# A change to a kernel

A Trainium2 kernel in Tile for eight cores. Each change is traced through the code before it is run; then its result is given, and at the end why.

## The inputs

From the reference program:

~~~python
kernel_name = 'mk_macaron_d1_jaxref_r4_bab598'
_drawn_inputs = setup_float32
def setup_float32(seed: int=0):
    np.random.seed(seed)
    _w = jnp.asarray
    def _L0_attn_setup():
        import jax, jax.numpy as jnp
        import numpy as np
        import math
        HIDDEN = 512
        NUM_HEADS = 16
        HEAD_SIZE = HIDDEN // NUM_HEADS
        BATCH = 2
        SEQ = 512
        key = jax.random.key(0)
        k_x, k_wq, k_bq, k_wo, k_bo = jax.random.split(key, 5)
        scale_in = 1.0 / math.sqrt(HIDDEN)
        return {'x': jax.random.normal(k_x, (BATCH, SEQ, HIDDEN), dtype=jnp.float32), 'Wqkv': jax.random.normal(k_wq, (HIDDEN, 3 * HIDDEN), dtype=jnp.float32) * scale_in, 'bqkv': jax.random.normal(k_bq, (3 * HIDDEN,), dtype=jnp.float32) * 0.01, 'Wo': jax.random.normal(k_wo, (HIDDEN, HIDDEN), dtype=jnp.float32) * scale_in, 'bo': jax.random.normal(k_bo, (HIDDEN,), dtype=jnp.float32) * 0.01}
    _L0_attn_in = _L0_attn_setup()
    def _L0_ffn_setup():
        import jax, jax.numpy as jnp
        import numpy as np
        B, S, D_IN, D_OUT = (4, 512, 512, 512)
        EPS = 1e-10
        key = jax.random.key(0)
        kx, kw, kb = jax.random.split(key, 3)
        x = jax.random.normal(kx, (B, S, D_IN), dtype=jnp.float32)
        weight = jax.random.normal(kw, (D_OUT, D_IN), dtype=jnp.float32) * 0.02
        bias = jax.random.normal(kb, (D_OUT,), dtype=jnp.float32) * 0.02
        return {'x': x, 'weight': weight, 'bias': bias}
    _L0_ffn_in = _L0_ffn_setup()
    _d = {'L0_attn_x': _L0_attn_in['x'], 'L0_attn_Wqkv': _L0_attn_in['Wqkv'], 'L0_attn_bqkv': _L0_attn_in['bqkv'], 'L0_attn_Wo': _L0_attn_in['Wo'], 'L0_attn_bo': _L0_attn_in['bo'], 'L0_ffn_weight': _L0_ffn_in['weight'], 'L0_ffn_bias': _L0_ffn_in['bias']}
    _x0 = _d['L0_attn_x']
    _d['L0_attn_x'] = jax.random.normal(jax.random.fold_in(jax.random.key(0), 1), (4, 1024, 512), dtype=_x0.dtype)
    del _x0
    return _d
def setup_float32(seed=0):
    import zlib
    import numpy as np
    out = dict(_drawn_inputs(seed))
    spreads = {}
    factors = {'L0_attn_bqkv': 5.845, 'L0_attn_bo': 5.996}
    for name, (base, spread) in spreads.items():
        noise = np.random.default_rng([zlib.crc32(name.encode()), seed]).standard_normal(out[name].shape)
        drawn = base * np.exp(spread * noise) if base else spread * noise
        out[name] = jnp.asarray(drawn.astype(out[name].dtype))
    for name, factor in factors.items():
        out[name] = (out[name] * factor).astype(out[name].dtype)
    return out
def setup_inputs():
    return {k: jnp.asarray(v).astype(jnp.bfloat16) for k, v in setup_float32(0).items()}
~~~

## The kernel

This version passes the check below. Lines that stand in the diff are not repeated here, as marked.

~~~python
import math
from concourse import bass, mybir
from concourse.libnrt import (
    PhysicalAddress,
    get_dma_mask_from_physical,
    logical_to_physical_core_id,
)
BF = mybir.dt.bfloat16
F32 = mybir.dt.float32
I32 = mybir.dt.int32
ACTF = mybir.ActivationFunctionType
ALU = mybir.AluOpType
AX = mybir.AxisListType
ENG = mybir.EngineType
D = 512
H = 16
HD = 32
VW = HD + 1
T = 4
LN_EPS = 1e-5
# ... lines 21 to 26 stand in the diff
    pa = PhysicalAddress.from_phys(phys)
    return pa, get_dma_mask_from_physical(arm.pa.phys, phys)
def kernel(tc, ins, outs):
    nc = tc.nc
    x_d = ins["L0_attn_x"]
    wqkv_d = ins["L0_attn_Wqkv"]
    bqkv_d = ins["L0_attn_bqkv"]
    wo_d = ins["L0_attn_Wo"]
    bo_d = ins["L0_attn_bo"]
    wf_d = ins["L0_ffn_weight"]
    bf_d = ins["L0_ffn_bias"]
    out_d = outs[0]
    with (
        tc.sbuf_pool(name="const", bufs=1) as cp,
        tc.sbuf_pool(name="work", bufs=2) as wp,
        tc.psum_pool(name="ps", bufs=2) as ps,
        tc.manual_schedule(engines={ENG.PE, ENG.Activation, ENG.DVE, ENG.Pool}),
    ):
        warm = cp.tile([128, 1], F32, name="warm")
        nc.vector.memset(warm[:], 0.0)
        ones_bf = cp.tile([128, D], BF, name="ones_bf")
        nc.vector.memset(ones_bf[:], 1.0)
        ones_f = cp.tile([128, 128], F32, name="ones_f")
        nc.vector.memset(ones_f[:], 1.0)
        wf = cp.tile([128, 4, D], BF, name="wf")
        for a in range(2):
            nc.scalar.dma_start(
                out=wf[:, 2 * a:2 * a + 2],
                in_=wf_d.rearrange("(a p) i -> p a i", p=128)[:, 2 * a:2 * a + 2],
            )
        nc.scalar.activation(warm[:], warm[:], ACTF.Exp)
        pid = nc.sync.partition_id()
        xs = cp.tile([128, T, D], BF, name="xs")
        xsrc = x_d.rearrange("(b) (t i g) d -> b g i t d", g=2, i=128)
        xmine = xsrc[bass.ds(pid // 2, 1), bass.ds(pid % 2, 1)].squeeze(0).squeeze(0)
        nc.sync.dma_start(out=xs[:, 0], in_=xmine[:, 0])
        nc.sync.dma_start(out=xs[:, 1:4], in_=xmine[:, 1:4])
        bfr = cp.tile([128, D], BF, name="bfr")
        nc.sync.dma_start(out=bfr[:], in_=bf_d[:].unsqueeze(0).broadcast_to([128, D]))
        wq = cp.tile([128, 4, 3 * D], BF, name="wq")
        wqv = wqkv_d.rearrange("(a p) n -> p a n", p=128)
        nc.sync.dma_start(out=wq[:, :, D:2 * D], in_=wqv[:, :, D:2 * D])
        bq12 = cp.tile([12, 128], BF, name="bq12")
        nc.sync.dma_start(out=bq12[:], in_=bqkv_d.rearrange("(f p) -> f p", p=128))
        for s in (2, 0):
            nc.sync.dma_start(out=wq[:, :, s * D:(s + 1) * D], in_=wqv[:, :, s * D:(s + 1) * D])
        bor = cp.tile([128, D], BF, name="bor")
        wo = cp.tile([128, 4, D], BF, name="wo")
        nc.sync.dma_start(out=wo[:], in_=wo_d.rearrange("(a p) n -> p a n", p=128))
        nc.sync.dma_start(out=bor[:], in_=bo_d[:].unsqueeze(0).broadcast_to([128, D]))
        ident = cp.tile([128, 128], BF, name="ident")
        nc.gpsimd.affine_select(
            out=ident[:], in_=ones_bf[:, 0:128], pattern=[[-1, 128]], compare_op=ALU.is_equal,
            fill=0.0, base=0, channel_multiplier=1,
        )
        masks = cp.tile([128, 2, 2, 64], BF, name="masks")
        for g in range(2):
            for lo, blk, own in ((0, 0, False), (64, 0, True), (0, 1, True), (64, 1, False)):
                nc.gpsimd.affine_select(
                    out=masks[lo:lo + 64, g, blk], in_=ones_bf[lo:lo + 64, 0:64],
                    pattern=[[1, 64]], compare_op=ALU.is_ge, fill=0.0,
                    base=0 if own else g - 1, channel_multiplier=-1,
                )
        ppid = nc.gpsimd.partition_id()
        mask = cp.tile([128, 1, 2, 64], BF, name="mask")
        nc.gpsimd.tensor_copy(out=mask[:], in_=masks[:, bass.ds(ppid % 2, 1)])
        kb = [cp.tile([128, 4, 4, 64], BF, name=f"kb{t}") for t in range(T)]
        vb = [cp.tile([128, 2, H, VW], BF, name=f"vb{t}") for t in range(T)]
        qz = [cp.tile([128, 4, 4, 128], BF, name=f"qz{t}") for t in range(T)]
        ga = [cp.tile([128, 8, D], BF, name=f"ga{t}") for t in range(T)]
        NPT = 4
        pts = [cp.tile([128, 2, 4, 128], BF, name=f"pt{i}") for i in range(NPT)]
        pds = [cp.tile([128, 64 + 1024], BF, name=f"pd{i}") for i in range(NPT)]
        def zero(ap):
            nc.gpsimd.memset(ap.bitcast(F32), 0.0)
        for t in range(T):
            nc.gpsimd.memset(vb[t][0:64, 0, :, HD:VW], 1.0)
            nc.gpsimd.memset(vb[t][64:128, 1, :, HD:VW], 1.0)
# ... lines 105 to 154 stand in the diff
                nc.tensor.matmul(dummy[:], lhsT=ones_bf[:, 0:128], rhs=ones_bf[:], start=True, stop=True)
        keep_warm(6)
        asum = cp.tile([128, 4], F32, name="asum")
        wr = cp.tile([128, 4, 4, 128], BF, name="wr")
        wtT = cp.tile([128, 4, D], BF, name="wtT")
        for a in range(4):
            tp = ps.tile([128, 4, 128], BF, name="tp", tag="mm")
            for i in range(4):
                nc.tensor.transpose(tp[:, i], wf[:, a, i * 128:(i + 1) * 128], ident[:])
            if a != 1:
                nc.vector.tensor_reduce(
                    out=asum[:, a:a + 1], in_=wf[:, a], axis=AX.X, op=ALU.add,
                    apply_absolute_value=True,
                )
            else:
# ... lines 170 to 179 stand in the diff
        inv_n = 1.0 / (D * D)
        nc.vector.tensor_scalar(thr[:, 0:1], scl[:], scalar1=0.5 * inv_n, scalar2=0.5 * W_EPS, op0=ALU.mult, op1=ALU.add)
        nc.vector.tensor_scalar(thr[:, 1:2], scl[:], scalar1=-0.5 * inv_n, scalar2=-0.5 * W_EPS, op0=ALU.mult, op1=ALU.add)
# ... lines 183 to 208 stand in the diff
            sems=3 * T,
        ) as cc:
            ksem, vsem, gsem = cc.sems[0:T], cc.sems[T:2 * T], cc.sems[2 * T:3 * T]
            def to_peer(sem, moves):
                inc = 0
                for arm in tc.SwitchCoreId([ENG.Pool]):
                    pa, mask_ = _target(arm, arm.logical % 8 ^ 1)
                    inc = mask_.bit_count() * len(moves)
                    for dst, src in moves:
                        cc.remote_dma(
                            dst, src, remote_sem=sem, pid=pa.pnc, routing_id=pa.rid,
                            dma_engine_mask=mask_,
# ... lines 221 to 392 stand in the diff
                    if arm.logical % 8 == 0:
                        nc.sync.dma_start(out=dst[:, 0, 0], in_=ob[:])
                        nc.sync.dma_start(out=dst[:, 0, 1], in_=ga[c][:, 1])
# ... lines 396 to 451 stand in the diff
~~~

## The check

Each version is built for the chip and then run in the instruction-level simulator with its race detector on. The run must end, and the outputs must be finite and agree with the reference within bounds. A version can fail by a data race, a semaphore race, a deadlock, NaN or inf, wrong values, a read of memory that it has not written, or a refusal by the build. The simulator fills memory that was never written with NaN and refuses most reads of bytes that still belong to an earlier tile. Tile gives a tile its slot at its first write; tiles of one tag take their slots in the order in which the code first writes them, while other ready work may be reordered; a deadlock over slots is found when the kernel is built.

## Change 1, to the kernel above

~~~diff
--- before.py
+++ after.py
@@ -21,6 +21,62 @@
 W_EPS = 1e-10
 def input_shard_spec():
     return {}
+class _Order:
+    def __init__(self, **slots):
+        self.free = {}
+        self.tasks = []
+        self.events = {}
+        self.slots = {k: [0.0] * n for k, n in slots.items()}
+    def add(self, prio, gen):
+        self.tasks.append([prio, len(self.tasks), gen, None, False])
+    def set(self, name, t):
+        self.events[name] = t
+    def release(self, name, t):
+        self.slots[name].append(t)
+    def _ask(self, task, value):
+        try:
+            task[3] = task[2].send(value)
+        except StopIteration:
+            task[4] = True
+    def run(self):
+        while True:
+            best = None
+            for task in list(self.tasks):
+                if task[4]:
+                    continue
+                if task[3] is None:
+                    self._ask(task, None)
+                while not task[4]:
+                    what = task[3][0]
+                    if what == "wait" and task[3][1] in self.events:
+                        self._ask(task, self.events[task[3][1]])
+                    else:
+                        break
+                if task[4] or task[3][0] == "wait":
+                    continue
+                if task[3][0] == "slot":
+                    have = self.slots[task[3][1]]
+                    if not have:
+                        continue
+                    key = (max(min(have), task[3][2]), task[0], task[1])
+                else:
+                    eng, cost, ready = task[3]
+                    key = (max(ready, self.free.get(eng, 0.0)), task[0], task[1])
+                if best is None or key < best[0]:
+                    best = key, task
+            if best is None:
+                break
+            key, task = best
+            if task[3][0] == "slot":
+                have = self.slots[task[3][1]]
+                have.remove(min(have))
+                self._ask(task, key[0])
+            else:
+                eng, cost, _ = task[3]
+                end = key[0] + cost
+                self.free[eng] = end
+                self._ask(task, end)
+        assert all(t[4] for t in self.tasks), [(t[0], t[3]) for t in self.tasks if not t[4]]
 def _target(arm, rank):
     base = arm.logical - arm.logical % 8
     phys = logical_to_physical_core_id(base + rank, arm.node_id_4, trn_type="TRN2")
@@ -105,50 +161,70 @@
         zero(qz[0][:].rearrange("p f r q -> p (f r q)"))
         for i in range(NPT):
             zero(pds[i][:, 0:512])
+        order = _Order(mm=2, sc=2, pv=1, pt=NPT, pd=NPT)
+        PE, ACT, DVE, POOL = "pe", "act", "dve", "pool"
+        HOP = 150
         act_copy, dve_copy = nc.scalar.copy, nc.vector.tensor_copy
-        def rsqrt(eng, var, tag):
+        def rsqrt(which, t, var, tag):
+            eng = nc.vector if which == DVE else nc.gpsimd
+            cost = [70, 70, 70, 190, 130, 190, 130] if which == DVE else [150] * 7
             v = wp.tile([128, 1], F32, name="rv" + tag)
             w = wp.tile([128, 1], F32, name="rw" + tag)
             y = [wp.tile([128, 1], F32, name=f"ry{i}" + tag) for i in range(3)]
             u = [wp.tile([128, 1], F32, name=f"ru{i}" + tag) for i in range(2)]
+            t = yield which, cost[0], t
             eng.tensor_scalar(v[:], var, scalar1=LN_EPS, scalar2=None, op0=ALU.add)
+            yield which, cost[1], t
             eng.tensor_scalar(w[:], var, scalar1=LN_EPS, scalar2=-0.5, op0=ALU.add, op1=ALU.mult)
-            yield
+            t = yield which, cost[2], t + 125
             eng.tensor_scalar(
                 y[0][:].bitcast(I32), v[:].bitcast(I32), scalar1=-0.5, scalar2=float(0x5F376908),
                 op0=ALU.mult, op1=ALU.add,
             )
-            yield
             for i, c in enumerate((1.5008789, 1.5000006)):
+                t = yield which, cost[3 + 2 * i], t + 125
                 eng.tensor_scalar(u[i][:], y[i][:], scalar1=y[i][:], scalar2=w[:], op0=ALU.mult, op1=ALU.mult)
-                yield
+                t = yield which, cost[4 + 2 * i], t + 125
                 eng.tensor_scalar(y[i + 1][:], u[i][:], scalar1=c, scalar2=y[i][:], op0=ALU.add, op1=ALU.mult)
-                yield
-            return y[2]
-        def normed(eng, src, tag):
+            return y[2], t
+        def normed(which, t, src, tag):
             st = wp.tile([128, 6], F32, name="st" + tag)
             mv = wp.tile([128, 2], F32, name="mv" + tag)
+            t = yield DVE, 602, t
             nc.vector.bn_stats(st[:], src)
-            yield
+            t = yield DVE, 75, t + 125
             nc.vector.bn_aggr(mv[:], st[:])
-            yield
-            rs = yield from rsqrt(eng, mv[:, 1:2], tag)
+            rs, t = yield from rsqrt(which, t + HOP, mv[:, 1:2], tag)
             z = wp.tile([128, D], BF, name="z" + tag)
+            t = yield DVE, 400, t + HOP
             nc.vector.tensor_scalar(z[:], src, scalar1=mv[:, 0:1], scalar2=rs[:], op0=ALU.subtract, op1=ALU.mult)
-            yield
-            return z
-        def transposed(z, tag, copy):
+            return z, t
+        def transposed(t, z, tag, split=False):
+            s = yield "slot", "mm", t + HOP
+            t = yield PE, 260, s
             tp = ps.tile([128, 4, 128], BF, name="tpz" + tag, tag="mm")
             for i in range(4):
                 nc.tensor.transpose(tp[:, i], z[:, i * 128:(i + 1) * 128], ident[:])
             zt = wp.tile([128, 4, 128], BF, name="zt" + tag)
-            copy(zt[:], tp[:])
-            return zt
-        def ffn(zt):
-            y = ps.tile([128, D], F32, name="y", tag="mm")
+            if split:
+                t1 = yield ACT, 265, t + HOP
+                act_copy(zt[:, 0:2], tp[:, 0:2])
+                t2 = yield DVE, 320, t + HOP
+                dve_copy(zt[:, 2:4], tp[:, 2:4])
+                t = max(t1, t2)
+            else:
+                t = yield ACT, 478, t + HOP
+                act_copy(zt[:], tp[:])
+            order.release("mm", t + HOP)
+            return zt, t
+        def product(t, lhsT, rhs, shape, name):
+            s = yield "slot", "mm", t + HOP
+            t = yield PE, 980, s
+            y = ps.tile(shape, F32, name=name, tag="mm")
+            flat = y[:] if len(shape) == 2 else y[:].rearrange("p h d -> p (h d)")
             for i in range(4):
-                nc.tensor.matmul(y[:], lhsT=zt[:, i], rhs=wtT[:, i], start=i == 0, stop=i == 3)
-            return y
+                nc.tensor.matmul(flat, lhsT=lhsT[:, i], rhs=rhs[:, i], start=i == 0, stop=i == 3)
+            return y, t
         dummy = ps.tile([128, D], F32, name="dummy", tag="sc")
         def keep_warm(n):
             for _ in range(n):
@@ -170,10 +246,11 @@
                 junk = wp.tile([128, D], BF, name="junk")
                 nc.scalar.activation(junk[:], wf[:, a], ACTF.Abs, accum_out=asum[:, a:a + 1])
             nc.scalar.copy(wr[:, :, a, :], tp[:])
-            keep_warm(2)
+            keep_warm(1)
+        keep_warm(2)
         tot_ps = ps.tile([128, 4], F32, name="mm")
         nc.tensor.matmul(tot_ps[:], lhsT=ones_f[:], rhs=asum[:], start=True, stop=True)
-        keep_warm(14)
+        keep_warm(16)
         scl = cp.tile([128, 1], F32, name="scl")
         nc.vector.tensor_reduce(out=scl[:], in_=tot_ps[:], axis=AX.X, op=ALU.add)
         thr = cp.tile([128, 3], F32, name="thr")
@@ -183,26 +260,35 @@
         nc.vector.tensor_scalar(thr[:, 2:3], scl[:], scalar1=0.5 * inv_n, scalar2=None, op0=ALU.mult)
         half = thr[:, 2:3]
         def ternary():
+            t = 0
             for i in range(4):
                 up = wp.tile([128, D], BF, name="up")
                 dn = wp.tile([128, D], BF, name="dn")
                 src = wr[:, i].rearrange("p a b -> p (a b)")
+                yield DVE, 263, t
                 nc.vector.tensor_scalar(up[:], src, scalar1=thr[:, 0:1], scalar2=None, op0=ALU.is_gt)
-                yield
+                t = yield DVE, 263, t
                 nc.vector.tensor_scalar(dn[:], src, scalar1=thr[:, 1:2], scalar2=None, op0=ALU.is_lt)
-                yield
+                t = yield DVE, 335, t + 125
                 nc.vector.tensor_tensor(wtT[:, i], up[:], dn[:], op=ALU.subtract)
-                yield
+                t -= 335
+            order.set("wt", t + 335 + HOP)
         hbf = cp.tile([128, D], F32, name="hbf")
         nc.gpsimd.tensor_scalar(hbf[:], bfr[:], scalar1=0.5, scalar2=None, op0=ALU.mult)
         xb = [cp.tile([128, D], F32, name=f"xb{t}") for t in range(T)]
-        for t in range(2):
-            nc.gpsimd.tensor_tensor(xb[t][:], xs[:, t], hbf[:], op=ALU.add)
         x1 = [cp.tile([128, D], F32, name=f"x1{t}") for t in range(T)]
         x1b = [cp.tile([128, D], F32, name=f"x1b{t}") for t in range(T)]
         bo2 = cp.tile([128, D], F32, name="bo2")
         bvb = cp.tile([128, 4, 128], BF, name="bvb")
         bq = cp.tile([128, 12], F32, name="bq")
+        def pool_early():
+            for t in range(T):
+                f = yield POOL, 1107, 0
+                nc.gpsimd.tensor_tensor(xb[t][:], xs[:, t], hbf[:], op=ALU.add)
+                order.set(f"xb{t}", f + HOP)
+            for t in range(1, T):
+                yield POOL, 1150, 0
+                zero(qz[t][:].rearrange("p f r q -> p (f r q)"))
         with tc.collective(
             replica_groups=[list(range(8))],
             shared_outs=[*(k[:] for k in kb), *(v[:] for v in vb), *(g[:] for g in ga)],
@@ -221,172 +307,232 @@
                         )
                 return inc
             def qkv_bias():
+                s = yield "slot", "mm", 3000
+                t = yield PE, 60, s
                 bp = ps.tile([128, 12], BF, name="bqp", tag="mm")
                 nc.tensor.transpose(bp[:], bq12[:], ident[0:12, 0:12])
+                t = yield DVE, 80, t + HOP
                 nc.vector.tensor_copy(bq[:], bp[:])
-            def out_bias():
+                order.release("mm", t + HOP)
+                order.set("bq", t)
+                t = yield POOL, 550, 9000
                 nc.gpsimd.tensor_copy(out=bvb[:], in_=bq[:, 8:12].unsqueeze(2).broadcast_to([128, 4, 128]))
-                bp = ps.tile([128, D], F32, name="bp", tag="mm")
-                for i in range(4):
-                    nc.tensor.matmul(bp[:], lhsT=bvb[:, i], rhs=wo[:, i], start=i == 0, stop=i == 3)
+                bp, t = yield from product(t, bvb, wo, [128, D], "bp")
+                t = yield DVE, 602, t + HOP
                 nc.vector.tensor_tensor(bo2[:], bp[:], bor[:], op=ALU.add)
-            def head(t):
-                early = t < 2
-                eng = nc.vector if early else nc.gpsimd
-                z = yield from normed(eng, xs[:, t], "a")
-                zt = transposed(z, "a", act_copy)
-                yield
-                y = ffn(zt)
-                nc.vector.scalar_tensor_tensor(x1[t][:], y[:], half, xb[t][:], op0=ALU.mult, op1=ALU.add)
-                yield
-                z = yield from normed(eng, x1[t][:], "b")
-                yield
-                zt = transposed(z, "b", act_copy)
-                yield
+                order.release("mm", t + HOP)
+                order.set("bo", t + HOP)
+            def head(i):
+                early = i < 2
+                z, t = yield from normed(DVE if early else POOL, 0, xs[:, i], "a")
+                zt, t = yield from transposed(t, z, "a")
+                w = yield "wait", "wt"
+                b = yield "wait", f"xb{i}"
+                y, t = yield from product(max(t, w), zt, wtT, [128, D], "y")
+                t = yield DVE, 663, max(b, t + HOP)
+                nc.vector.scalar_tensor_tensor(x1[i][:], y[:], half, xb[i][:], op0=ALU.mult, op1=ALU.add)
+                order.release("mm", t + HOP)
+                order.set(f"x1{i}", t + HOP)
+                z, t = yield from normed(DVE if early else POOL, t + 125, x1[i][:], "b")
+                zt, tz = yield from transposed(t, z, "b")
+                t = yield "slot", "mm", tz + HOP
                 kp = ps.tile([128, 4, 2, 64], F32, name="kp", tag="mm")
                 for f in range(4):
-                    for i in range(4):
+                    t = yield PE, 260, t
+                    for j in range(4):
                         nc.tensor.matmul(
                             kp[:, f].rearrange("p u c -> p (u c)"),
-                            lhsT=wq[:, i, D + f * 128:D + (f + 1) * 128], rhs=zt[:, i],
-                            start=i == 0, stop=i == 3,
+                            lhsT=wq[:, j, D + f * 128:D + (f + 1) * 128], rhs=zt[:, j],
+                            start=j == 0, stop=j == 3,
                         )
-                    yield
-                act_copy(kb[t][:, :, 0:4:3], kp[:])
-                kinc = to_peer(ksem[t], [(kb[t][:, f, p], kb[t][:, f, q]) for f in range(4) for p, q in ((1, 0), (2, 3))])
-                yield
-                vp = ps.tile([128, H, HD], F32, name="vp", tag="mm")
-                for i in range(4):
-                    nc.tensor.matmul(
-                        vp[:].rearrange("p h d -> p (h d)"), lhsT=zt[:, i], rhs=wq[:, i, 2 * D:3 * D],
-                        start=i == 0, stop=i == 3,
-                    )
-                yield
-                act_copy(vb[t][0:64, 0, :, 0:HD], vp[0:64])
-                dve_copy(vb[t][64:128, 1, :, 0:HD], vp[64:128])
-                vinc = to_peer(
-                    vsem[t],
-                    [(vb[t][64:128, 0], vb[t][0:64, 0]), (vb[t][0:64, 1], vb[t][64:128, 1])],
-                )
-                yield
-                if t == 0:
-                    qkv_bias()
+                t = yield ACT, 478, t + HOP
+                act_copy(kb[i][:, :, 0:4:3], kp[:])
+                order.release("mm", t + HOP)
+                order.add(0, exchange_k(i, t + HOP))
+                t = yield "slot", "mm", tz + HOP
                 qp = ps.tile([128, 4, 128], F32, name="qp", tag="mm")
                 for f in range(4):
-                    for i in range(4):
+                    t = yield PE, 260, t
+                    for j in range(4):
                         nc.tensor.matmul(
-                            qp[:, f], lhsT=wq[:, i, f * 128:(f + 1) * 128], rhs=zt[:, i],
-                            start=i == 0, stop=i == 3,
+                            qp[:, f], lhsT=wq[:, j, f * 128:(f + 1) * 128], rhs=zt[:, j],
+                            start=j == 0, stop=j == 3,
                         )
-                    yield
+                order.add(0, queries(i, qp, t + HOP))
+                vp, t = yield from product(tz, zt, wq[:, :, 2 * D:3 * D], [128, H, HD], "vp")
+                t1 = yield ACT, 478, t + HOP
+                act_copy(vb[i][0:64, 0, :, 0:HD], vp[0:64])
+                t2 = yield DVE, 598, t + HOP
+                dve_copy(vb[i][64:128, 1, :, 0:HD], vp[64:128])
+                t = max(t1, t2)
+                order.release("mm", t + HOP)
+                order.add(0, exchange_v(i, t + HOP))
+                yield "wait", "bo"
+                yield POOL, 1217, t
+                nc.gpsimd.tensor_tensor(x1b[i][:], x1[i][:], bo2[:], op=ALU.add)
+                order.set(f"x1b{i}", t + HOP)
+            def queries(i, qp, t):
+                b = yield "wait", "bq"
                 qb = wp.tile([128, 4, 128], BF, name="qb")
+                t = yield DVE, 602, max(t, b)
                 nc.vector.tensor_tensor(
                     qb[:], qp[:], bq[:, 0:4].unsqueeze(2).broadcast_to([128, 4, 128]), op=ALU.add,
                 )
-                yield
+                order.release("mm", t + HOP)
+                t += HOP
                 for r in range(4):
-                    eng.tensor_copy(out=qz[t][32 * r:32 * r + 32, :, r], in_=qb[32 * r:32 * r + 32])
-                    yield
-                cc.wait_inc(ksem[t], kinc, acquire=[kb[t][:, :, 1:3]])
-                cc.wait_inc(vsem[t], vinc, acquire=[vb[t][64:128, 0], vb[t][0:64, 1]])
-                if t == 0:
-                    out_bias()
-                if t + 2 < T:
-                    nc.gpsimd.tensor_tensor(xb[t + 2][:], xs[:, t + 2], hbf[:], op=ALU.add)
-                nc.gpsimd.tensor_tensor(x1b[t][:], x1[t][:], bo2[:], op=ALU.add)
-                if t + 1 < T:
-                    zero(qz[t + 1][:].rearrange("p f r q -> p (f r q)"))
-            pvs = {}
+                    if i < 2:
+                        f = yield DVE, 202, t
+                        nc.vector.tensor_copy(out=qz[i][32 * r:32 * r + 32, :, r], in_=qb[32 * r:32 * r + 32])
+                    else:
+                        f = yield POOL, 550, t
+                        nc.gpsimd.tensor_copy(out=qz[i][32 * r:32 * r + 32, :, r], in_=qb[32 * r:32 * r + 32])
+                order.set(f"q{i}", f + HOP)
+            def exchange_k(i, t):
+                t = yield POOL, 900, t
+                inc = to_peer(ksem[i], [(kb[i][:, f, p], kb[i][:, f, q]) for f in range(4) for p, q in ((1, 0), (2, 3))])
+                t = yield POOL, 100, t + 1800
+                cc.wait_inc(ksem[i], inc, acquire=[kb[i][:, :, 1:3]])
+                order.set(f"k{i}", t + HOP)
+            def exchange_v(i, t):
+                t = yield POOL, 700, t
+                inc = to_peer(
+                    vsem[i],
+                    [(vb[i][64:128, 0], vb[i][0:64, 0]), (vb[i][0:64, 1], vb[i][64:128, 1])],
+                )
+                t = yield POOL, 100, t + 1800
+                cc.wait_inc(vsem[i], inc, acquire=[vb[i][64:128, 0], vb[i][0:64, 1]])
+                order.set(f"v{i}", t + HOP)
+            steps = [(c, tt, f) for c in range(T) for tt in range(c + 1) for f in range(4)]
+            parts = [None] * len(steps)
             count = [0, 0]
-            def scores(step):
-                c, tt, f = step
-                dg = tt == c
-                sc = ps.tile([128, 2, 4, 128], F32, name="sc")
-                k = count[dg]
-                count[dg] += 1
-                lhs = [kb[tt][:, f, 2 * u:2 * u + 2, :].rearrange("p a b -> p (a b)") for u in range(2)]
-                if dg:
-                    half_sc = sc[:, 0, 0:2].rearrange("p a (b q) -> p (a b) q", b=2)
-                    nc.tensor.matmul(half_sc, lhsT=lhs[1], rhs=qz[c][:, f, :, 64:128], start=True, stop=True)
-                    nc.tensor.matmul(sc[:, 1], lhsT=lhs[0], rhs=qz[c][:, f], start=True, stop=True)
-                    pt = pds[k % NPT]
-                    v = pt[:, 64:1088].rearrange("p (b r q) -> p b r q", b=2, r=4)
-                    nc.scalar.activation(v[:, 0, :, 0:64], half_sc, ACTF.Exp, scale=1.0 / math.sqrt(HD))
-                    nc.scalar.activation(v[:, 1], sc[:, 1], ACTF.Exp, scale=1.0 / math.sqrt(HD))
-                else:
-                    for u in range(2):
-                        nc.tensor.matmul(sc[:, u], lhsT=lhs[u], rhs=qz[c][:, f], start=True, stop=True)
-                    pt = pts[k % NPT]
-                    nc.scalar.activation(pt[:], sc[:], ACTF.Exp, scale=1.0 / math.sqrt(HD))
-                return pt
-            def causal(step, pt):
-                if step[0] == step[1]:
-                    v = pt[:, 64:1088].rearrange("p (b r q) -> p b r q", b=2, r=4)[:, :, :, 0:64]
-                    nc.vector.tensor_tensor(
-                        v, v, mask[:, 0].unsqueeze(2).broadcast_to([128, 2, 4, 64]), op=ALU.mult,
-                    )
-            def values(step, pt, first):
-                c, tt, f = step
-                if first:
-                    pvs[c] = [ps.tile([128, 8, VW], F32, name=f"pv{b}", bufs=1) for b in range(2)], [True, True]
-                pv, fresh = pvs[c]
-                bank = f // 2
-                for r in range(4):
-                    h = 4 * f + r
-                    for u in range(2):
-                        if tt == c:
-                            o = 576 + 128 * r if u == 0 else 128 * r
-                            lhs = pt[:, o:o + 128]
-                        else:
-                            lhs = pt[:, u, r]
-                        nc.tensor.matmul(
-                            pv[bank][:, h % 8, :], lhsT=lhs, rhs=vb[tt][:, u, h, :],
-                            start=fresh[bank], stop=tt == c and u == 1, skip_group_check=True,
+            def scores():
+                for k, (c, tt, f) in enumerate(steps):
+                    t = yield "wait", f"q{c}"
+                    t = max(t, (yield "wait", f"k{tt}"))
+                    dg = tt == c
+                    t = yield "slot", "sc", t
+                    t = yield PE, 400 if dg else 500, t
+                    sc = ps.tile([128, 2, 4, 128], F32, name="sc")
+                    lhs = [kb[tt][:, f, 2 * u:2 * u + 2, :].rearrange("p a b -> p (a b)") for u in range(2)]
+                    if dg:
+                        half_sc = sc[:, 0, 0:2].rearrange("p a (b q) -> p (a b) q", b=2)
+                        nc.tensor.matmul(half_sc, lhsT=lhs[1], rhs=qz[c][:, f, :, 64:128], start=True, stop=True)
+                        nc.tensor.matmul(sc[:, 1], lhsT=lhs[0], rhs=qz[c][:, f], start=True, stop=True)
+                    else:
+                        for u in range(2):
+                            nc.tensor.matmul(sc[:, u], lhsT=lhs[u], rhs=qz[c][:, f], start=True, stop=True)
+                    parts[k] = sc
+                    order.set(f"sc{k}", t + HOP)
+            def exps():
+                for k, (c, tt, f) in enumerate(steps):
+                    t = yield "wait", f"sc{k}"
+                    sc = parts[k]
+                    dg = tt == c
+                    t = yield "slot", "pd" if dg else "pt", t
+                    n = count[dg]
+                    count[dg] += 1
+                    t = yield ACT, 742 if dg else 904, t
+                    if dg:
+                        half_sc = sc[:, 0, 0:2].rearrange("p a (b q) -> p (a b) q", b=2)
+                        pt = pds[n % NPT]
+                        v = pt[:, 64:1088].rearrange("p (b r q) -> p b r q", b=2, r=4)
+                        nc.scalar.activation(v[:, 0, :, 0:64], half_sc, ACTF.Exp, scale=1.0 / math.sqrt(HD))
+                        nc.scalar.activation(v[:, 1], sc[:, 1], ACTF.Exp, scale=1.0 / math.sqrt(HD))
+                    else:
+                        pt = pts[n % NPT]
+                        nc.scalar.activation(pt[:], sc[:], ACTF.Exp, scale=1.0 / math.sqrt(HD))
+                    parts[k] = pt
+                    order.release("sc", t + HOP)
+                    order.set(f"exp{k}", t + HOP)
+            def masks_on():
+                for k, (c, tt, f) in enumerate(steps):
+                    t = yield "wait", f"exp{k}"
+                    if tt == c:
+                        t = yield DVE, 340, t
+                        v = parts[k][:, 64:1088].rearrange("p (b r q) -> p b r q", b=2, r=4)[:, :, :, 0:64]
+                        nc.vector.tensor_tensor(
+                            v, v, mask[:, 0].unsqueeze(2).broadcast_to([128, 2, 4, 64]), op=ALU.mult,
                         )
-                        fresh[bank] = False
-            def tail(c):
+                        t += HOP
+                    order.set(f"p{k}", t)
+            def values():
+                for k, (c, tt, f) in enumerate(steps):
+                    t = yield "wait", f"p{k}"
+                    t = max(t, (yield "wait", f"v{tt}"))
+                    if tt == 0 and f == 0:
+                        t = max(t, (yield "slot", "pv", t))
+                        pv, fresh = [ps.tile([128, 8, VW], F32, name=f"pv{b}", bufs=1) for b in range(2)], [True, True]
+                    t = yield PE, 225, t
+                    pt, bank = parts[k], f // 2
+                    for r in range(4):
+                        h = 4 * f + r
+                        for u in range(2):
+                            if tt == c:
+                                o = 576 + 128 * r if u == 0 else 128 * r
+                                lhs = pt[:, o:o + 128]
+                            else:
+                                lhs = pt[:, u, r]
+                            nc.tensor.matmul(
+                                pv[bank][:, h % 8, :], lhsT=lhs, rhs=vb[tt][:, u, h, :],
+                                start=fresh[bank], stop=tt == c and u == 1, skip_group_check=True,
+                            )
+                            fresh[bank] = False
+                    order.release("pd" if tt == c else "pt", t + HOP)
+                    if tt == c and f == 3:
+                        order.add(6 + c, tail(c, pv, t + HOP))
+            def tail(c, pv, t):
                 last = c == T - 1
-                eng = nc.vector if last else nc.gpsimd
-                pv = pvs[c][0]
                 rd = wp.tile([128, 2, 8], F32, name="rd")
                 at = wp.tile([128, H, HD], BF, name="at")
+                t = yield DVE, 230, t
                 for b in range(2):
                     nc.vector.reciprocal(rd[:, b], pv[b][:, :, HD])
+                t = yield DVE, 670, t + 100
                 for b in range(2):
                     nc.vector.tensor_tensor(
                         at[:, 8 * b:8 * b + 8], pv[b][:, :, 0:HD],
                         rd[:, b].unsqueeze(2).broadcast_to([128, 8, HD]), op=ALU.mult,
                     )
-                yield
-                yield
-                att = transposed(at[:].rearrange("p h d -> p (h d)"), "o", act_copy)
-                yield
-                op = ps.tile([128, D], F32, name="op", tag="mm")
-                for i in range(4):
-                    nc.tensor.matmul(op[:], lhsT=att[:, i], rhs=wo[:, i], start=i == 0, stop=i == 3)
+                order.release("pv", t + HOP)
+                att, t = yield from transposed(t, at[:].rearrange("p h d -> p (h d)"), "o", last)
+                b = yield "wait", f"x1b{c}"
+                op, t = yield from product(t, att, wo, [128, D], "op")
                 x2 = wp.tile([128, D], F32, name="x2")
+                t = yield DVE, 602, max(b, t + HOP)
                 nc.vector.tensor_tensor(x2[:], op[:], x1b[c][:], op=ALU.add)
-                yield
-                z = yield from normed(eng, x2[:], "c")
-                x2b = wp.tile([128, D], F32, name="x2b")
-                nc.gpsimd.tensor_tensor(x2b[:], x2[:], hbf[:], op=ALU.add)
-                yield
-                zt = transposed(z, "c", act_copy)
-                yield
-                y = ffn(zt)
-                yield
+                order.release("mm", t + HOP)
+                order.add(7, bias2(c, x2, t + HOP))
+                z, t = yield from normed(DVE if last else POOL, t + 125, x2[:], "c")
+                zt, t = yield from transposed(t, z, "c", last)
+                x2b = yield "wait", f"x2b{c}"
+                y, t = yield from product(t, zt, wtT, [128, D], "y")
                 ob = cp.tile([128, D], BF, name=f"ob{c}")
-                nc.vector.scalar_tensor_tensor(ob[:], y[:], half, x2b[:], op0=ALU.mult, op1=ALU.add)
+                t = yield DVE, 663, t + HOP
+                nc.vector.scalar_tensor_tensor(ob[:], y[:], half, x2bs[c][:], op0=ALU.mult, op1=ALU.add)
+                order.release("mm", t + HOP)
+                order.add(0, gather(c, ob, t + HOP))
+            x2bs = {}
+            def bias2(c, x2, t):
+                t = yield POOL, 1217, t
+                x2bs[c] = wp.tile([128, D], F32, name="x2b")
+                nc.gpsimd.tensor_tensor(x2bs[c][:], x2[:], hbf[:], op=ALU.add)
+                order.set(f"x2b{c}", t + HOP)
+            def gather(c, ob, t):
+                t = yield POOL, 500, t
+                total = 0
                 for arm in tc.SwitchCoreId([ENG.Pool]):
                     me = arm.logical % 8
+                    total = sum(_target(arm, r)[1].bit_count() for r in range(1, 8))
                     if me:
                         pa, m = _target(arm, 0)
                         cc.remote_dma(
                             ga[c][:, me], ob[:], remote_sem=gsem[c], pid=pa.pnc, routing_id=pa.rid,
                             dma_engine_mask=m,
                         )
-                    else:
-                        total = sum(_target(arm, r)[1].bit_count() for r in range(1, 8))
+                yield POOL, 300, t + 3000
+                for arm in tc.SwitchCoreId([ENG.Pool]):
+                    if arm.logical % 8 == 0:
                         cc.wait_inc(gsem[c], total, acquire=[ga[c][:]])
                 dst = out_d.rearrange("b (t i g) d -> t i b g d", g=2, i=128)[c]
                 for arm in tc.SwitchCoreId([ENG.SP]):
@@ -396,56 +542,13 @@
                         nc.sync.dma_start(
                             out=dst[:, 1:4], in_=ga[c][:, 2:8].rearrange("p (b g) d -> p b g d", g=2),
                         )
-            def advance(g, n):
-                for _ in range(n):
-                    if next(g, g) is g:
-                        return True
-                return False
-            steps = [(c, tt, f) for c in range(T) for tt in range(c + 1) for f in range(4)]
-            heads = [head(t) for t in range(T)]
-            tern = ternary()
-            n0 = 0
-            while not advance(heads[0], 1):
-                n0 += 1
-                advance(tern, 2 if n0 > 1 else 0)
-                if n0 == 9:
-                    for _ in tern:
-                        pass
-                if n0 > 12:
-                    advance(heads[1], 1)
-            LAG = 2
-            side, pts_of = [heads[1]], {}
-            rate = {}
-            def emit_values(k):
-                step = steps[k]
-                c = step[0]
-                values(step, pts_of.pop(k), k == 0 or steps[k - 1][0] != c)
-                if k == len(steps) - 1 or steps[k + 1][0] != c:
-                    side.append(tail(c))
-                    advance(side[-1], 1)
-            for k, step in enumerate(steps):
-                c = step[0]
-                if k == 0 or steps[k - 1][0] != c:
-                    if c:
-                        while not advance(heads[c], 1):
-                            pass
-                    if c == 0:
-                        side.append(heads[2])
-                    if c == 2:
-                        side.append(heads[3])
-                pts_of[k] = scores(step)
-                if k >= LAG:
-                    causal(steps[k - LAG], pts_of[k - LAG])
-                for g in list(side):
-                    if advance(g, 8 if g is heads[1] else 3 if g in heads else 2):
-                        side.remove(g)
-                if k >= LAG:
-                    emit_values(k - LAG)
-            for k in range(len(steps) - LAG, len(steps)):
-                causal(steps[k], pts_of[k])
-            for k in range(len(steps) - LAG, len(steps)):
-                emit_values(k)
-            while side:
-                for g in list(side):
-                    if advance(g, 1):
-                        side.remove(g)
+            order.add(1, ternary())
+            order.add(0, scores())
+            order.add(0, exps())
+            order.add(0, masks_on())
+            order.add(1, values())
+            for t in range(T):
+                order.add(2 + t, head(t))
+            order.add(8, qkv_bias())
+            order.add(9, pool_early())
+            order.run()
~~~

### Trace

1. Hunks in order.
 - `_Order` is new: a build-time list scheduler with engine clocks, events and slot counts `mm=2, sc=2, pv=1, pt=4, pd=4`.
 - `rsqrt`, `normed`, `transposed` and `product` now yield (engine, cost, ready). They use the `wp` names `rv`, `rw`, `ry`, `ru`, `st`, `mv`, `z`, `zt` and the PSUM tag `mm`.
 - The `keep_warm` counts change (dummy matmuls on tag `sc`).
 - `ternary` sets event `wt`. `pool_early` writes all `xb` tiles and zeroes `qz[1..3]`.
 - `qkv_bias` absorbs `out_bias`. `head`, `queries`, `exchange_k` and `exchange_v` split one old generator, touching `ksem` and `vsem`.
 - `scores`, `exps`, `masks_on` and `values` replace the LAG loop (`sc`, `pts`, `pds`, `pv0`, `pv1`).
 - `tail`, `bias2` and `gather` split the old tail (`x2`, `x2b`, `ob`, `gsem`).
 - All four heads are added before `order.run()`.

2. PSUM size. `mm` holds at most [128,512] F32, 2048 bytes, one bank times 2. `sc` is 4096 bytes, two banks times 2. `pv0` and `pv1` take one padded bank each. The sum is 2 + 4 + 2 = 8 banks, which fits.

3. Are `mm` slots safe? `product` asks `yield "slot", "mm"` before its `ps.tile`, and `order.release("mm", ...)` is called after the reader is emitted. At most one earlier `mm` tile therefore lacks an emitted reader when another is written. The one holder that waits on an event is `qp`, since `queries` waits for `bq`. `qkv_bias` asks for its slot at 3000, while any `y`, hence any `qp`, needs `wt`, which cannot be set before DVE has run 4 x (263 + 263 + 335) = 3444. That suspicion closes on `yield "slot", "mm", 3000`.

4. Are `pts` and `pds` safe? `exps` takes a `pt` or `pd` slot, and `values` releases it after the matmuls of that step are emitted. Index n = 4 reuses buffer 0 only after one release of that kind, and releases come in step order. The consumer is thus ahead in the code, which closes it.

5. Work-pool tiles are the other rotating resource: `tc.sbuf_pool(name="work", bufs=2)`. `_Order` holds no slot entry for `st`, `mv`, `rv`, `z` or `zt`. All four heads call `normed(..., xs[:, i], "a")`, so `mva` has two slots for four tiles. Its lifetime is long: `bn_aggr` writes it, `rsqrt` reads `mv[:, 1:2]`, and the closing `tensor_scalar(z[:], src, scalar1=mv[:, 0:1], ...)` reads the mean. Question: can `_Order` emit a third `bn_aggr` before the first `z`?

6. DVE timeline from the code. Ties go by priority: ternary 1, head i 2 + i, qkv_bias 8.
 - 0: up0, ends 263; dn0, ends 526; its subtract is ready at 651.
 - 526: head 0 `bn_stats`, ends 1128; aggr ready 1253.
 - 1128: subtract 0, ends 1463; up1, dn1 end 1989; subtract ready 2114.
 - 1989: head 0 `bn_aggr`, ends 2064 (first `mva`).
 - 2064: head 1 `bn_stats`, ends 2666.
 - 2666: subtract 1, ends 3001; up2, dn2 end 3527.
 - 3527: head 0 `v`, `w`, end 3667; `y0` ready 3722.
 - 3667: subtract 2, ends 4002; up3, dn3 end 4528; subtract ready 4653.
 - 4528: head 0 `y0`, ends 4598.
 - 4598: head 1 `bn_aggr`, ends 4673 (second `mva`).
 - 4673: subtract 3, ends 5008; ternary is done.

7. Continued.
 - 5008: head 0 `u0`, ends 5198; `y1` ready 5323.
 - 5198: head 1 `v`, `w`, end 5338.
 - 5338: head 0 `y1`, ends 5468; `u1` ready 5593.
 - 5468: head 1 `y0`, ends 5538; `u0` ready 5663.
 - 5538: both are still in their 125 gaps, so head 2 `bn_stats` (ready 0, priority 4) goes, ends 6140; aggr ready 6265.
 - 6140: head 0 `u1`, ends 6330; 6330: head 1 `u0`, ends 6520.
 - 6520: head 0 `y2`, ends 6650; its `z` is ready at 6650 + HOP = 6800.
 - 6650: head 1 `y1`, ends 6780; its `u1` is ready 6905.
 - 6780: the keys are head 0 `z` 6800, head 1 `u1` 6905, head 2 `bn_aggr` 6780 with priority 4, head 3 `bn_stats` 6780 with priority 5, qkv copy 6780 with priority 8. Head 2 `bn_aggr` is emitted.

8. Consequence. The third `mva` tile is first written by head 2's `bn_aggr`, emitted before head 0's `z` and head 1's `z`, the last readers of the two earlier `mva` tiles. Both slots are held. DVE is named in `tc.manual_schedule(engines={... ENG.DVE ...})`, so its instructions keep code order, and the Trainium skill states that VectorE's queue is strict FIFO. `bn_aggr` of head 2 needs a slot that only a later instruction of the same engine can free. That is a cycle over slots.

9. Could something else free a slot? The `z` reads of heads 0 and 1 are both on `nc.vector`, and `mv` has no other pool or larger `bufs`. The removed driver kept this in bounds: `side` started with `heads[1]` alone, `heads[2]` joined later and `heads[3]` only at c == 2, so few heads were in `normed` together. Does `st` fail sooner? Head 2's `bn_stats` at 5538 follows the `bn_aggr` of heads 0 and 1, so `sta` has a free slot. `mva` is the first blocked tag.

10. Remaining places, briefly. The `wait_inc` calls in `exchange_k` and `exchange_v` follow their sends by the events that gate them, with `inc` from `to_peer`. `x2bs[c]` is set by `bias2` before `x2b{c}`, which `tail` awaits. `values` waits for `v{tt}` before reading `vb`. None precedes step 8.

11. Forecast: the scheduler accounts for PSUM and probability buffers but not for the two-slot work tags. It fixes a DVE order in which a third `mva` write stands ahead of the reads that release the first two. The build should find this as a slot deadlock before any simulation.

Verdict before the run: it deadlocks (chance of passing: 7 in 100).

### Result

The version deadlocked.

~~~text
concourse.bass_interp.DeadlockException: Deadlock detected!
Tile mva_280 (needed by I-342, InstBNStatsAggregate from kernel.py::196) is waiting for a slot of tag 'mva' (without tag= or offset=, a tile's tag is its name) of pool 'work' (bufs=2); all of that tag's slots are held by mva_276, mva_278.
If the tiles on a line above must be live at the same time, raise bufs= for their tag or give some of them another tag.
Core 0, ins I-350, InstTensorScalarPtr from kernel.py::200 deadlocked waiting for instruction I-342, InstBNStatsAggregate from kernel.py::196 to start in instruction I-350
Core 0, ins I-351, InstTensorScalarPtr from kernel.py::186 deadlocked waiting for instruction I-350, InstTensorScalarPtr from kernel.py::200 to start in instruction I-351
Core 0, ins I-353, InstMatmult from kernel.py::207 deadlocked waiting for instruction I-350, InstTensorScalarPtr from kernel.py::200 to complete in instruction I-353
Core 0, ins I-354, InstMatmult from kernel.py::207 deadlocked waiting for instruction I-350, InstTensorScalarPtr from kernel.py::200 to complete in instruction I-354
Core 0, ins I-354, InstMatmult from kernel.py::207 deadlocked waiting for instruction I-353, InstMatmult from kernel.py::207 to start in instruction I-354
Core 0, ins I-355, InstMatmult from kernel.py::207 deadlocked waiting for instruction I-354, InstMatmult from kernel.py::207 to start in instruction I-355
Core 0, ins I-356, InstMatmult from kernel.py::207 deadlocked waiting for inst
~~~

## Trying a fix

Step 8 found this fault. I-342 at line 196 is head 2's `bn_aggr`; `mva_276` and `mva_278` belong to heads 0 and 1. I-350 at line 200 is a releasing `z`. The other head tags and `qb` need four buffers too, and tail tiles get a bound.

~~~diff
--- before.py
+++ after.py
@@ -162,5 +162,5 @@
         for i in range(NPT):
             zero(pds[i][:, 0:512])
-        order = _Order(mm=2, sc=2, pv=1, pt=NPT, pd=NPT)
+        order = _Order(mm=2, sc=2, pv=1, pt=NPT, pd=NPT, tail=2)
         PE, ACT, DVE, POOL = "pe", "act", "dve", "pool"
         HOP = 150
@@ -169,8 +169,8 @@
             eng = nc.vector if which == DVE else nc.gpsimd
             cost = [70, 70, 70, 190, 130, 190, 130] if which == DVE else [150] * 7
-            v = wp.tile([128, 1], F32, name="rv" + tag)
-            w = wp.tile([128, 1], F32, name="rw" + tag)
-            y = [wp.tile([128, 1], F32, name=f"ry{i}" + tag) for i in range(3)]
-            u = [wp.tile([128, 1], F32, name=f"ru{i}" + tag) for i in range(2)]
+            v = wp.tile([128, 1], F32, name="rv" + tag, bufs=T)
+            w = wp.tile([128, 1], F32, name="rw" + tag, bufs=T)
+            y = [wp.tile([128, 1], F32, name=f"ry{i}" + tag, bufs=T) for i in range(3)]
+            u = [wp.tile([128, 1], F32, name=f"ru{i}" + tag, bufs=T) for i in range(2)]
             t = yield which, cost[0], t
             eng.tensor_scalar(v[:], var, scalar1=LN_EPS, scalar2=None, op0=ALU.add)
@@ -189,6 +189,6 @@
             return y[2], t
         def normed(which, t, src, tag):
-            st = wp.tile([128, 6], F32, name="st" + tag)
-            mv = wp.tile([128, 2], F32, name="mv" + tag)
+            st = wp.tile([128, 6], F32, name="st" + tag, bufs=T)
+            mv = wp.tile([128, 2], F32, name="mv" + tag, bufs=T)
             t = yield DVE, 602, t
             nc.vector.bn_stats(st[:], src)
@@ -196,5 +196,5 @@
             nc.vector.bn_aggr(mv[:], st[:])
             rs, t = yield from rsqrt(which, t + HOP, mv[:, 1:2], tag)
-            z = wp.tile([128, D], BF, name="z" + tag)
+            z = wp.tile([128, D], BF, name="z" + tag, bufs=2 if tag == "c" else T)
             t = yield DVE, 400, t + HOP
             nc.vector.tensor_scalar(z[:], src, scalar1=mv[:, 0:1], scalar2=rs[:], op0=ALU.subtract, op1=ALU.mult)
@@ -206,5 +206,5 @@
             for i in range(4):
                 nc.tensor.transpose(tp[:, i], z[:, i * 128:(i + 1) * 128], ident[:])
-            zt = wp.tile([128, 4, 128], BF, name="zt" + tag)
+            zt = wp.tile([128, 4, 128], BF, name="zt" + tag, bufs=T if tag in ("a", "b") else 2)
             if split:
                 t1 = yield ACT, 265, t + HOP
@@ -374,5 +374,5 @@
             def queries(i, qp, t):
                 b = yield "wait", "bq"
-                qb = wp.tile([128, 4, 128], BF, name="qb")
+                qb = wp.tile([128, 4, 128], BF, name="qb", bufs=T)
                 t = yield DVE, 602, max(t, b)
                 nc.vector.tensor_tensor(
@@ -484,4 +484,5 @@
             def tail(c, pv, t):
                 last = c == T - 1
+                t = yield "slot", "tail", t
                 rd = wp.tile([128, 2, 8], F32, name="rd")
                 at = wp.tile([128, H, HD], BF, name="at")
@@ -512,4 +513,5 @@
                 nc.vector.scalar_tensor_tensor(ob[:], y[:], half, x2bs[c][:], op0=ALU.mult, op1=ALU.add)
                 order.release("mm", t + HOP)
+                order.release("tail", t + HOP)
                 order.add(0, gather(c, ob, t + HOP))
             x2bs = {}
~~~

Each head tag and `qb` now has four buffers for its four tiles, so none is reused. At most two tails hold tiles when a third starts, which fits bufs=2. SBUF comes to about 201,000 bytes of roughly 212,900 per partition, so space is tight but should fit. What remains is a second fault that the build error hid, such as `total` in `gather`, now taken from the last arm and not from core 0's. Chance of passing: 77 in 100.

The patched version deadlocked.

~~~text
concourse.bass_interp.DeadlockException: Deadlock detected!
 Core 0 deadlocked waiting for Sem109 (collective_8_88), sem=80 is_ge 88 in instruction I-63634
 Core 0 deadlocked waiting for Sem96 (barrier_Pool_Activation_PE_DVE_SP_gather), sem=3 is_ge 4 in instruction I-44599
~~~

### A second try, on top of the first

The first try's cause was right: the slot deadlock is gone, and a second fault that it hid shows. Core 0 waits for 88 on `collective_8_88` and holds 80. Semaphore index 8 is `gsem[0]`, as `gsem` is `cc.sems[2 * T:3 * T]` with T = 4. In `gather`, change 1 sets `total` in every Pool arm, so after the loop it is the last arm's sum of `_target(arm, r)` masks over r = 1 to 7. The second loop announces that sum for core 0, where the passing kernel took it in core 0's own arm. The mask depends on the arm's core, so the sum need not match. The barrier line, at 3 of 4, likely only follows from this wait. The repair computes `total` inside the arm that announces it. `to_peer` keeps its unchanged count, which the run does not fault.

~~~diff
--- before.py
+++ after.py
@@ -523,8 +523,6 @@
             def gather(c, ob, t):
                 t = yield POOL, 500, t
-                total = 0
                 for arm in tc.SwitchCoreId([ENG.Pool]):
                     me = arm.logical % 8
-                    total = sum(_target(arm, r)[1].bit_count() for r in range(1, 8))
                     if me:
                         pa, m = _target(arm, 0)
@@ -536,4 +534,5 @@
                 for arm in tc.SwitchCoreId([ENG.Pool]):
                     if arm.logical % 8 == 0:
+                        total = sum(_target(arm, r)[1].bit_count() for r in range(1, 8))
                         cc.wait_inc(gsem[c], total, acquire=[ga[c][:]])
                 dst = out_d.rearrange("b (t i g) d -> t i b g d", g=2, i=128)[c]
~~~

Core 0 again announces the sum from its own arm, as in the passing kernel, where the seven senders met it; by the message that should be 80. The patch adds no tile and no semaphore. The run came as far as the gather wait without NaN or a race being reported, so the attention order looks sound. What remains is the later gathers, the SP stores and a comparison with the reference that has not yet been reached. Chance of passing: 90 in 100.

The patched version passed the check.

The run confirms that four buffers end the slot deadlock and that core 0's own count ends the wait; the patched version was not run on a chip. The patch cures both faults. The masks themselves are not printed. That 88 was the last arm's sum follows from the code and from the run in which only that line was moved. It gives up overlap of more than two tails, and no run tested the `tail` slot alone. The first try's wording about a third tail is loose: a third tail takes its slot only after another has released one, so with it two hold tiles. "need four buffers too" is unproven: the message blocked only `mva`. `to_peer` still keeps the last arm's `inc` and could be mended likewise.

## Why change 1 failed

Two rules decide the case. The message of the first run states one: a tile whose tag has all its slots held waits. With `manual_schedule` naming `ENG.DVE`, emission order is engine order on DVE, so a DVE write emitted before the reads on the same engine that would free a slot can never start. `_Order` counts only its own slots, and the tags of `work` were not among them. Before the change, the older driver ran `heads[0]` through first and added `heads[2]` and `heads[3]` to `side` later. For that first version no program exists, because the build stops at the deadlock.

The other rule is that `cc.wait_inc` declares a count and arms may declare different ones on one semaphore. A dependent inside an arm waits for that arm's count, and one after the join waits for the largest over the arms. In `gather` only core 0's arm declares one, so the stores after the join that read `ga[c]` wait for its number. A Python value assigned in every arm keeps the last arm's value after the loop. A count carried from there into core 0's arm can ask for increments that no sender owes, here 88 where 80 arrive. Before the change `total` was computed and used in one arm.

The trace in hindsight. The forecast was right, and by the real cause of the failure shown. Steps 6 to 8 decided it, and they hold: recounting every start and end from the printed costs gives the same values, including 4 x 861 = 3444 in step 3. Step 10 gives a loose reason for a true order: no event stands between a send and its `wait_inc` in `exchange_k` and `exchange_v`, where one generator simply emits the send first.

Step 8 inferred from `manual_schedule` that code order binds; the message settles that, since I-350 waits for I-342 to start. Step 9's doubt about `sta` is settled as well, because the named tag is `mva`.

The trace named no second fault, and there was one. Step 1 lists `gsem` among what the split of the tail touches, but of the `wait_inc` calls step 10 checks only those of the exchanges and leaves out the count in `gather`. The build's deadlock hid it until the first try. The patched version passed with the `mm`, `pt` and `pd` handling unchanged, which agrees with steps 3 and 4.

To carry over. When a change lets a build-time scheduler interleave more copies of one generator on an engine kept in code order, count for each rotating tag the copies that can write before the first copy's last read, and compare with `bufs`; slots the scheduler does not model are unprotected. When it also splits one loop over core arms into two, compute each count in the arm that announces it.
